# A change to a kernel

A Trainium2 kernel in raw Bass. Each change is traced through the code before it is run; then its result is given, and at the end why.

## The inputs

From the reference program:

~~~python
kernel_name = 'mk_gnn_ffn_d2_gnn_r8_1fa3ff'
~~~

The reference program's inputs, by name, type and shape:

~~~text
x: float32 [3750, 512]
src: int32 [60000]
dst: int32 [60000]
edge_type_8: int32 [60000]
edge_weight: float32 [60000]
L0_gnn_Wfc: float32 [8, 64, 512]
L0_gnn_Wa: float32 [8, 128]
L0_gnn_w1: float32 [256, 512]
L0_gnn_b1: float32 [256]
L0_gnn_w2: float32 [512, 256]
L0_gnn_b2: float32 [512]
L0_gnn_ln_g: float32 [512]
L0_gnn_ln_b: float32 [512]
L0_ffn_gate_weight: float32 [512, 16]
L0_ffn_w1: float32 [16, 512, 512]
L0_ffn_b1: float32 [16, 512]
L0_ffn_w2: float32 [16, 512, 512]
L0_ffn_b2: float32 [16, 512]
L1_gnn_W: float32 [512, 512]
L1_gnn_a_src: float32 [8, 64]
L1_gnn_a_dst: float32 [8, 64]
L1_gnn_et_emb: float32 [8, 8]
L1_gnn_ln_gamma: float32 [512]
L1_gnn_ln_beta: float32 [512]
L1_ffn_Wr: float32 [8, 512]
L1_ffn_br: float32 [8]
L1_ffn_W1: float32 [8, 512, 256]
L1_ffn_b1: float32 [8, 256]
L1_ffn_W2: float32 [8, 256, 512]
L1_ffn_b2: float32 [8, 512]
~~~

## The kernel

This version passes the check below. Parts that the changes do not touch are left out, as marked.

~~~python
from contextlib import ExitStack
import concourse.bass as bass
from concourse import mybir
F32 = mybir.dt.float32
BF16 = mybir.dt.bfloat16
I32 = mybir.dt.int32
ALU = mybir.AluOpType
ACT = mybir.ActivationFunctionType
AX = mybir.AxisListType.X
P = 128
N = 3750
D = 512
KC = D // P
NT = -(-N // P)
NPAD = NT * P
H, DH = 8, 64
E = 60000
CH = 16
GE = 256
J = GE // P
GC = 15
CL = GC * GE
EPAD = CH * CL
NG = EPAD // GE
NGR = -(-E // GE)
# ... lines 26 to 39 stand in the diff
OPEN = 4
SCALE_BLOCK = 16
SCALE_RING = 64
SLOTS = 8
LOOK = NT - SLOTS
RING = LOOK + 5
HD = D // 2
GP = NG // 2
WORD = 256
PAD_DST = NPAD - 1
EPS = 1e-5
BIG = 1.0e30
TB = 3
NB = NT // TB
BT = TB * P
DFF0 = 256
E0 = 16
CAP = N // E0 * 2
Q0 = 4
PQ = CAP // Q0
E1, DFF1 = 8, 256
F1 = DFF1 // P
# ... lines 62 to 68 stand in the diff
        self.eng, self.sem, self.base, self.k, self.i, self.per = eng, sem, 0, 0, None, 0
    def enter(self, i, per):
        self.base, self.k, self.i, self.per = self.base + self.k, 0, i, per
    def leave(self, rounds):
        assert self.k == self.per, (self.k, self.per)
        self.base, self.k, self.i = self.base + rounds * self.per, 0, None
    def __call__(self, ins):
        self.k += 1
        ins.then_inc(self.sem, 1)
        if self.i is None:
            self.eng.wait_ge(self.sem, self.base + self.k)
        else:
            self.eng.wait_ge(self.sem, self.i * self.per + (self.base + self.k))
def wait_here(eng, sem, value, passed):
    eng.wait_ge(sem, value)
    eng.sem_inc(passed, 1)
# ... lines 85 to 88 left out
def setup(k):
    nc = k.nc
    with ExitStack() as ctx:
        sem = lambda n: nc.alloc_semaphore(name="setup_" + n)
        sb = lambda n, s, d: ctx.enter_context(nc.sbuf_tensor("setup_" + n, s, d))
        consts_ready, chain_sem, pool_chain = sem("consts_ready"), sem("chain"), sem("pool_chain")
        gate_i = sb("gate_i", [P, 1], I32)
# ... lines 96 to 98 left out
        spread_at = sb("spread_at", [P, HT * H + P], F32)
        shifts = sb("shifts", [P, 30], I32)
        one_i = sb("one_i", [P, 30], I32)
        with nc.Block() as block:
            @block.gpsimd
            def _(pool):
# ... lines 105 to 107 left out
                g.iota(gate_i[:, :], pattern=[[0, 1]], base=0, channel_multiplier=1)
# ... lines 109 to 111 left out
                iota(spread_at[:, :], [[1, HT * H + P]], base=-HT * H)
                g.memset(one_i[:, :], 1)
                chain(g.iota(shifts[:, :], pattern=[[-1, 30]], base=29, channel_multiplier=0))
                pool.sem_inc(consts_ready, 1)
                g.memset(k.ones[:, :], 1.0)
                chain(g.memset(k.ident[:, :], 0.0))
                g.affine_select(out=k.ident[:, :], in_=k.ident[:, :], compare_op=ALU.not_equal, fill=1.0, base=0,
                                pattern=[[-1, P]], channel_multiplier=1)
                chain(g.memset(k.before[:, :], 1.0))
                g.affine_select(out=k.before[:, :], in_=k.before[:, :], compare_op=ALU.is_gt, fill=0.0, base=0,
                                pattern=[[1, P]], channel_multiplier=-1)
            @block.vector
            def _(dve):
                v = nc.vector
                chain = Chain(dve, chain_sem)
                v.memset(k.eps[:, :], EPS)
                v.memset(k.tiny[:, :], 1e-10)
                v.memset(k.zero_bf[:, :], 0.0)
                dve.wait_ge(consts_ready, 1)
# ... lines 131 to 137 stand in the diff
                v.tensor_scalar(k.valid[:, :], k.node[:, :], float(N), None, ALU.is_lt)
                chain(v.tensor_copy(pmod[:, :], pmod_i[:, :]))
                v.tensor_scalar(k.spread[:, :], spread_at[:, :], pmod[:, 0:1], None, ALU.is_equal)
                v.tensor_copy(k.kind[:, :], pmod[:, 0:1])
                v.tensor_copy(k.half_tile[:, 0:1], pmod[:, 1:2])
                v.tensor_scalar(k.half_tile[:, 1:2], pmod[:, 1:2], float(HT), None, ALU.add)
                v.tensor_scalar(k.head_sel[:, :], k.iota[:, 0:H], pmod[:, 0:1], None, ALU.is_equal)
                v.tensor_scalar(k.head_sel_t[:, :], q7[0:H, :], k.pid[0:H, 0:1], None, ALU.is_equal)
                v.tensor_scalar(k.chunk_sel[:, 1:CH + 1], k.iota[:, 0:CH], pmod[:, 1:2], None, ALU.is_equal)
def normalise(k, out, t):
    return k.nc.vector.tensor_scalar(out, k.x[:, t, :], k.mv[:, t, 0:1], k.rstd[:, bass.ds(t, 1)], ALU.subtract, ALU.mult)
def front(k, name, layer, I, w_dram, a_src_dram, a_dst_dram):
    nc = k.nc
    slope = 0.01 if layer == 0 else 0.2
    with ExitStack() as ctx:
        sem = lambda n: nc.alloc_semaphore(name=name + n)
        sb = lambda n, s, d: ctx.enter_context(nc.sbuf_tensor(name + n, s, d))
        e = sb("e", [P, CL], F32)
        d = sb("d", [P, CL], F32)
        edge = sb("edge", [P, 3, CL], F32)
        spread_out = k.alpha
        wide = sb("wide", [P, CL + 2], F32)
        TO = 16
        NOH = NG * J // TO
        bf_view = lambda at, n: e[:, at:at + n // 2].bitcast(BF16)
        oh_lo = bf_view(0, 2 * TO * P).rearrange("p (u t n) -> p u t n", u=2, t=TO)
        oh_hi = bf_view(TO * P, 2 * TO * NT).rearrange("p (u t n) -> p u t n", u=2, t=TO)
        dst_i, src_i = (e[:, TO * (P + NT) + n * NG * J:TO * (P + NT) + (n + 1) * NG * J].bitcast(I32) for n in range(2))
        part_i = d[:, 0:2 * NG * J].bitcast(I32).rearrange("p (a n) -> p a n", a=2)
        split = d[:, 2 * NG * J:3 * NG * J].bitcast(BF16).rearrange("p (a n) -> p a n", a=2)
        upper = d[:, 3 * NG * J:4 * NG * J]
        lo_hi = upper.bitcast(BF16).rearrange("p (a n) -> p a n", a=2)
        hist, first, dump, empty = (d[:, 4 * NG * J + n * NT:4 * NG * J + (n + 1) * NT] for n in range(4))
# ... lines 171 to 177 stand in the diff
        hn, a_b = (early[:, n * 2 * 2 * D:(n + 1) * 2 * 2 * D].bitcast(F32).rearrange("p (a d) -> p a d", a=2) for n in range(2))
        late_rows = edge[:, 2, 0:S].bitcast(BF16)
        row_slots = [a.rearrange("p (r n) -> p r n", r=2) for a in (early[:, :], late_rows)]
        onehot = w[:, :, :].rearrange("p c n -> p (c n)").bitcast(BF16).rearrange("p (u a n) -> p u a n", u=OH, a=2)
        masked = z
        hn_t = lambda c, at: (k.alpha[:, at] if c == KC - 1 else edge[:, c, at])
        bounds = edge[:, 0:2, :].rearrange("p a n -> p (a n)").bitcast(BF16).rearrange("p (a n) -> p a n", a=4)
        PREV, NEXT, TO_FIRST, TO_LAST = range(4)
        bn = sb("bn", [P, 2, SBT, 6], F32)
        table = sb("table", [P, 3, NT, H], BF16)
        s_src, s_dst_nodes = sb("s_src", [P, NT, H], F32), sb("s_dst", [P, NT, H], F32)
        room = d[:, KC * D:]
        rest = room[:, 0:NT * H].rearrange("p (t h) -> p t h", h=H)
        by_kind = room[:, NT * H:NT * H + P].rearrange("p (c h) -> p c h", h=H)
        et = room[:, NT * H + P:NT * H + P + H]
# ... lines 193 to 200 stand in the diff
        carry_sum = sb("carry_sum", [H, CH + 2], F32)
        flags = wide[:, 0:CL].bitcast(BF16).rearrange("p (a n) -> p a n", a=2)
        group_of = w[:, 0:2, 0:STEPS]
        if layer == 0:
            dst_rows = k.columns[0:GP, :, :].rearrange("p n j -> p (n j)")[:, 0:2 * GE].rearrange("p (a n) -> p a n", a=2)
        rows = sb("rows", [H, CH], F32)
        back = sb("back", [P, CH], F32)
        init = sb("init", [P, 1], F32)
        loaded, chain_sem, scan_chain = sem("loaded"), sem("chain"), sem("scan_chain")
        x_padded, x_loaded = sem("x_padded"), [sem(f"x_loaded{b}") for b in range(NT // SBT)]
        lists_loaded, dst_loaded, parts_ready, parts_stored = sem("lists_loaded"), sem("dst_loaded"), sem("parts_ready"), sem("parts_stored")
        filled, table_filled, onehots_made, onehots_used, hist_ready, ranks_ready, first_ready = (
            sem("filled"), sem("table_filled"), sem("onehots_made"), sem("onehots_used"), sem("hist_ready"), sem("ranks_ready"), sem("first_ready"))
        var_ready, std_ready, hn_ready, hn_turned, hn_t_ready = (
            sem("var_ready"), sem("std_ready"), sem("hn_ready"), sem("hn_turned"), sem("hn_t_ready"))
        wa_ready, scored, s_copied, s_stored, scattered, table_ready = (
            sem("wa_ready"), sem("scored"), sem("s_copied"), sem("s_stored"), sem("scattered"), sem("table_ready"))
        z_ready, z_copied, z_stored = sem("z_ready"), sem("z_copied"), [sem(f"z_stored{u}") for u in range(2)]
        gathered = [sem(f"gathered{n}") for n in range(GS * J)]
        turned, turn_copied = sem("turned"), sem("turn_copied")
        d_loaded = [sem(f"d_loaded{r}") for r in range(DR)]
        keys_loaded, tiles_loaded = ([sem(f"{n}_loaded{u}") for u in range(2)] for n in ("keys", "tiles"))
        onehot_ready, selected, mask_done, block_done = sem("onehot_ready"), sem("selected"), sem("mask_done"), sem("block_done")
        wide_loaded, bounds_ready, bounds_stored, bounds_loaded = (
            sem("wide_loaded"), sem("bounds_ready"), sem("bounds_stored"), sem("bounds_loaded"))
        kinds_loaded, kinds_ready, kinds_spread, mod_read = sem("kinds_loaded"), sem("kinds_ready"), sem("kinds_spread"), sem("mod_read")
        to_pe, from_pe, to_act, from_act = sem("to_pe"), sem("from_pe"), sem("to_act"), sem("from_act")
        back_pe, back_out, back_act = sem("back_pe"), sem("back_out"), sem("back_act")
        rows_loaded, columns_ready, columns_made, wide_read, flags_ready, logs_in, logs_out = (
            sem(n) for n in ("rows_loaded", "columns_ready", "columns_made", "wide_read", "flags_ready", "logs_in", "logs_out"))
# ... lines 231 to 241 stand in the diff
        turns_at = TURNS_AT[layer]
        turn_order = [turns_at[m] for m in sorted(turns_at)]
        with nc.Block() as block:
            @block.sync
            def _(sp):
                def load_x(b):
                    rows = I["x"] if layer == 0 else k.x_rows
                    last = NT // SBT - 1
                    full = SBT - 1 if layer == 0 and b == last else SBT
                    sp.dma_start(k.x[:, b * SBT:b * SBT + full, :],
                                 rows[b * SBT * P:(b * SBT + full) * P, :].rearrange("(t p) d -> p t d", p=P)).then_inc(x_loaded[b], 16)
                    if layer == 0 and b == last:
                        sp.wait_ge(x_padded, 1)
                        sp.dma_start(k.x[0:N - (NT - 1) * P, NT - 1, :], rows[(NT - 1) * P:N, :]).then_inc(x_loaded[b], 16)
                load_x(0)
# ... lines 257 to 261 left out
                if layer == 0:
# ... lines 263 to 265 left out
                    sp.dma_start(k.src_chunks[:, :], I["src_chunks"][:, G0 * J * CH:]).then_inc(lists_loaded, 16)
                    sp.dma_start(dst_rows.bitcast(I32), I["dst_list"][1:1 + EPAD].rearrange("(a g n) -> g a n", a=2, n=GE)).then_inc(rows_loaded, 16)
# ... lines 268 to 271 left out
                for c in range(CH):
                    rows = slice(c * H, (c + 1) * H)
# ... lines 274 to 282 left out
                keys, tiles = (a.rearrange("(c f) -> c f", c=CH)[:, 0:S] for a in (k.src_key, k.src_tile))
                def load_rows(c):
                    if c >= 2:
                        sp.wait_ge(onehot_ready, (c - 1) * TBLK)
                    sp.dma_start(row_slots[c % 2][:, 0, :], keys[c].partition_broadcast(P)).then_inc(keys_loaded[c % 2], 16)
                    if c >= 2:
                        sp.wait_ge(mask_done, (c - 1) * TBLK)
                    sp.dma_start(row_slots[c % 2][:, 1, :], tiles[c].partition_broadcast(P)).then_inc(tiles_loaded[c % 2], 16)
# ... lines 291 to 297 left out
                    if layer == 0 and n == 10:
                        sp.wait_ge(parts_stored, 32)
                        load_rows(0)
                    sp.wait_ge(z_copied, n + 1)
                    sp.dma_start(k.z_rows.rearrange("(t p) d -> t p d", p=P)[n], z[:, n % 2, :]).then_inc(z_stored[n % 2], 16)
                sp.wait_ge(z_ready, NT)
                load_rows(1)
                load_rows(2)
                load_rows(3)
                if layer == 1:
                    sp.dma_start(bounds, k.run_bounds.rearrange("a p n -> p a n")).then_inc(bounds_loaded, 16)
                for c in range(4, CH):
                    load_rows(c)
                if layer == 0:
                    sp.wait_ge(bounds_ready, 4)
                    sp.dma_start(k.run_bounds.rearrange("a p n -> p a n"), bounds).then_inc(bounds_stored, 16)
# ... lines 314 to 323 stand in the diff
                    nc.gpsimd.memset(k.x[:, NT - 1, :], 0.0).then_inc(x_padded, 1)
                    nc.gpsimd.memset(z[:, :, :], -BIG).then_inc(filled, 1)
                    pool.wait_ge(lists_loaded, 32)
                if layer == 0:
                    pool.wait_ge(s_stored, 16)
                else:
                    pool.wait_ge(s_copied, 2)
                for i in range(PICKS_BEFORE[layer]):
                    pick(i)
                if layer == 0:
                    pool.wait_ge(first_ready, 1)
                    pool.wait_ge(table_filled, 16)
                for n in range(NT):
                    pool.indirect_dma_start(k.first_scores[:, :], bass.IndirectOffsetOnAxis(k.first_edge[:, n:n + 1], 0),
                                            s_dst_nodes[:, n, :], None).then_inc(scattered, 16)
                if layer == 1:
                    pool.wait_ge(s_stored, 16)
                for i in range(PICKS_BEFORE[layer], GS):
                    pick(i)
            @block.vector
            def _(dve):
# ... lines 345 to 383 left out
                for part in range(3):
                    ins = v.tensor_copy(table[:, part], left)
                    if part < 2:
                        chain(ins)
                        chain(v.tensor_tensor(rest[:, :, :], left, table[:, part], ALU.subtract))
# ... lines 389 to 391 left out
                def make_bounds(step):
                    if step == 0:
                        dve.wait_ge(wide_loaded, 16 * CH)
                        chain(v.tensor_tensor(bounds[:, PREV, :], dst[:, 0:CL], dst[:, 1:CL + 1], ALU.is_equal))
                    elif step == 1:
                        chain(v.tensor_tensor(bounds[:, NEXT, :], dst[:, 2:CL + 2], dst[:, 1:CL + 1], ALU.is_equal))
# ... lines 398 to 408 left out
                if layer == 0:
                    dve.wait_ge(dst_loaded, 32)
                    v.tensor_single_scalar(part_i[:, 0, :], src_i, P - 1, ALU.bitwise_and)
                    v.tensor_scalar(upper, src_i, float(HT * P), None, ALU.is_ge)
                    chain(v.tensor_single_scalar(part_i[:, 1, :], src_i, 7, ALU.logical_shift_right))
                    v.scalar_tensor_tensor(split[:, 0, :], upper, float(P), part_i[:, 0, :], ALU.mult, ALU.add)
                    chain(v.scalar_tensor_tensor(split[:, 1, :], upper, -float(HT), part_i[:, 1, :], ALU.mult, ALU.add))
# ... lines 416 to 419 left out
                    lanes = k.ps[7][:, 0:P]
                    chain(v.tensor_copy(lanes, k.iota))
                    for b in range(NOH):
                        if b >= 2:
                            dve.wait_ge(onehots_used, b - 1)
                        at = slice(b * TO, b * TO + TO)
                        v.tensor_tensor(oh_lo[:, b % 2], bcast_last(lo_hi[:, 0, at], P), lanes.unsqueeze(1).to_broadcast([P, TO, P]), ALU.is_equal)
                        v.tensor_tensor(oh_hi[:, b % 2], bcast_last(lo_hi[:, 1, at], NT), lanes[:, 0:NT].unsqueeze(1).to_broadcast([P, TO, NT]),
                                        ALU.is_equal).then_inc(onehots_made, 1)
# ... lines 429 to 431 left out
                    v.tensor_scalar(empty, hist, 0.0, None, ALU.is_equal)
# ... lines 433 to 443 left out
                else:
                    dve.wait_ge(kinds_loaded, 16 * CH + 16)
                    v.tensor_tensor(by_kind[:, :, :], et[:, :].unsqueeze(1).to_broadcast([P, CH, H]), bcast_last(k.chunk_sel[:, 1:CH + 1], H), ALU.mult)
                    chain(v.tensor_scalar(e[:, :], e[:, :].bitcast(I32), k.kind[:, 0:1], None, ALU.is_equal))
# ... lines 448 to 456 left out
                if layer == 0:
                    v.memset(ck, 0.0)
                    v.tensor_scalar(freed, k.steps[:, :], 1.0, None, ALU.add)
                    chain(v.tensor_scalar(g256, k.steps[:, :], float(GE), float(GE), ALU.mult, ALU.add))
                for m in range(PICKS + 1):
                    if layer == 0 and 4 <= m < 4 + NT - 1:
                        count_ends(m - 4)
                    if layer == 0 and m == 4 + NT:
                        chain(v.tensor_copy(kg[0:1, 0:NT - 1], kt[0:1, 0:NT - 1]))
                        chain(v.tensor_tensor(kt[:, 0:NT - 1], kt[:, 0:NT - 1], k.tile_iota[:, 0:NT - 1], ALU.add))
                    if layer == 0 and 5 + NT <= m < 5 + NT + NT - 1:
                        count_steps(m - 5 - NT)
                    if layer == 0 and m >= 3 and m % 10 == 3:
                        make_bounds(m // 10)
                    if m < PICKS:
                        c, b = m // TBLK, m % TBLK
                        if b == 0:
                            dve.wait_ge(keys_loaded[c % 2], c // 2 * 16 + 16)
# ... lines 475 to 481 stand in the diff
                        if b == 0:
                            dve.wait_ge(tiles_loaded[c % 2], c // 2 * 16 + 16)
# ... lines 484 to 491 stand in the diff
                    v.tensor_scalar(base_row[0:1, :], ck[0:1, :], -float(P), None, ALU.mult)
                    v.tensor_scalar(k.tile_end[:, :], kt[0:1, 0:NT - 1], 1.0, None, ALU.add)
                    v.tensor_copy(k.group_freed[:, :], freed[0:1, 0:NGR])
                    chain(v.tensor_tensor(steps_f, k.steps[:, :], ck, ALU.subtract))
                    for a in range(2):
                        ins = v.tensor_scalar(group_of[0:GP, a, :], steps_f[0:GP, :], -float(a * GP), k.pid[0:GP, 0:1], ALU.add, ALU.is_equal)
                    ins.then_inc(columns_ready, 1)
                    chain(v.scalar_tensor_tensor(cmp[0:1, :], ck[0:1, :], float(WORD), steps_f[0:1, :], ALU.mult, ALU.add))
                    v.tensor_scalar(k.step_word[:, :], cmp[0:1, :], float(WORD + 1), None, ALU.add)
            @block.tensor
            def _(pe):
                def turn(n):
                    pe.wait_ge(hn_ready, n + 1)
                    if n >= 2:
                        pe.wait_ge(hn_t_ready, n - 1)
# ... lines 507 to 509 left out
                def score(g):
# ... lines 511 to 514 left out
                    for c in range(KC):
                        mm = nc.tensor.matmul(k.ps[2 + g % 2][0:2 * H, 0:len(tiles) * P], wa[:, c, :], hn_t(c, slice(tiles[0] * P, (tiles[-1] + 1) * P)),
                                              start=(c == 0), stop=(c == KC - 1))
                    mm.then_inc(scored, 1)
                def turn_scores(g):
                    pe.wait_ge(s_taken, g + 1)
                    for j, n in enumerate(group_tiles(g)):
                        mm = nc.tensor.transpose(k.ps[5][:, n * 2 * H:(n + 1) * 2 * H], s_t[:, g % 2, j * P:(j + 1) * P], k.ident[0:2 * H, 0:2 * H])
# ... lines 523 to 540 left out
                for n in range(NT):
                    if n + LEAD < NT:
                        turn(n + LEAD)
                    if n % SG == SG - 1 or n == NT - 1:
                        score(n // SG)
                        if n >= SG:
                            turn_scores(n // SG - 1)
                turn_scores(NSG - 1)
                for n in range(NT):
                    if n >= 2:
                        pe.wait_ge(z_copied, n - 1)
                    for c in range(KC):
                        mm = nc.tensor.matmul(k.ps[3 + n % 2][:, :], hn_t(c, slice(n * P, (n + 1) * P)), w[:, c, :], start=(c == 0), stop=(c == KC - 1))
# ... lines 554 to 569 left out
                parts = table[:, :, :, :].rearrange("p s (a t) h -> p s a (t h)", a=2)
                def turn_block(m):
                    kind, n = turn_order[m]
                    if kind == "g":
                        for j in range(J):
                            pe.wait_ge(gathered[n * J + j], 16 * CH)
                    else:
                        pe.wait_ge(d_loaded[n % DR], (n // DR + 1) * 32)
                    if m >= 1:
                        pe.wait_ge(turn_copied, m)
                    for j in range(J):
                        block_in = picked[:, picked_at(n, j)] if kind == "g" else g_d[:, n % DR, j, :]
                        mm = nc.tensor.transpose(k.ps[0][:, j * P:(j + 1) * P], block_in, k.ident[:, :])
                    mm.then_inc(turned, 1)
                for m in range(PICKS + 1):
                    if m < PICKS:
# ... lines 586 to 594 stand in the diff
                        turn_block(turn_order.index(turns_at[m]))
                    if m >= 1:
# ... lines 597 to 603 stand in the diff
                    for j in range(J):
                        out = k.ps[5 + j][:, 0:STEPS]
                        for a in range(2):
                            nc.tensor.matmul(out, dst_rows[:, a, j * P:(j + 1) * P], group_of[0:GP, a, :], start=(a == 0), stop=False)
                        mm = nc.tensor.matmul(out, k.ones[0:1, :], base_row[0:1, :], start=False, stop=True)
                    mm.then_inc(columns_made, 1)
            @block.scalar
            def _(act):
                first = k.first_scores[0:EPAD].rearrange("(c g j p) h -> g j p c h", c=CH, g=GC, j=J)
                def root(b):
                    act.wait_ge(var_ready, b + 1)
                    nc.scalar.activation(std[:, b * SBT:(b + 1) * SBT], k.mv[:, b * SBT:(b + 1) * SBT, 1], ACT.Sqrt, bias=k.eps[:, 0:1]).then_inc(std_ready, 1)
                def load_dst(n):
                    for j in range(J):
                        act.dma_start(g_d[:, n % DR, j, :].rearrange("p (c h) -> p c h", c=CH), first[n, j]).then_inc(d_loaded[n % DR], 16)
                def take_scores(g):
# ... lines 620 to 625 left out
                    nc.scalar.copy(s_t[:, g % 2, 0:w_], k.ps[2 + g % 2][0:2 * H, 0:w_]).then_inc(s_taken, 1)
                root(0)
                root(1)
                for n in range(NT):
                    at = slice(n * P, (n + 1) * P)
# ... lines 631 to 634 left out
                    nc.scalar.copy(edge[:, :, at], turned_x[:, 0:KC - 1, :])
                    nc.scalar.copy(k.alpha[:, at], turned_x[:, KC - 1, :]).then_inc(hn_t_ready, 1)
                    if n >= LEAD and (n - LEAD) % SG == SG - 1:
                        take_scores((n - LEAD) // SG)
                for g in range((NT - LEAD) // SG, NSG):
                    take_scores(g)
                for n in range(NT):
# ... lines 642 to 646 left out
                    nc.scalar.copy(z[:, n % 2, :], k.ps[3 + n % 2][:, :]).then_inc(z_copied, 1)
                act.wait_ge(z_ready, NT)
                if layer == 0:
                    act.wait_ge(first_ready, 1)
                else:
                    act.wait_ge(mod_read, MP)
                for m, (kind, n) in enumerate(turn_order):
                    if (kind, n) == ("d", 0):
                        act.wait_ge(scattered, 16 * NT)
                        for r in range(DR):
                            load_dst(r)
                    act.wait_ge(turned, m + 1)
                    out = d[:, block_cols(n)] if kind == "d" else e[:, block_cols(G0 + n)]
                    nc.scalar.copy(out, k.ps[0][:, 0:GE]).then_inc(turn_copied, 1)
                    if kind == "d" and n + DR < GC:
# ... lines 662 to 668 stand in the diff
        av = k.alpha[:, :].rearrange("p (c g j h) -> p c g j h", c=CH, g=GC, j=J)
        TURNS = GC * J
        TG = 4
        TGS = -(-TURNS // TG)
        TR = 4
        turns_of = lambda u: range(u * TG, min(TURNS, (u + 1) * TG))
        backwards_of, values_of = (False, False, True, False, True), (0, 0, 1, 2, 1)
        ag = av.rearrange("p c g j h -> p (g j) c h")
        def take_back(copy, u):
            own = turns_of(u)
            return copy(ag[:, own.start:own.stop, :, :], k.ps[2 + u % TR][:, 0:len(own) * P].rearrange("p (n c h) -> p n c h", c=CH, h=H))
        with nc.Block() as block:
            @block.sync
            def _(sp):
                sp.wait_ge(bounds_stored if layer == 0 else bounds_loaded, 16)
            @block.vector
            def _(dve):
# ... lines 686 to 745 left out
                for n in range(PIECES):
                    at = slice(n * PW, (n + 1) * PW)
# ... lines 748 to 755 left out
                for n in range(PIECES):
                    at = slice(n * PW, (n + 1) * PW)
                    v.scalar_tensor_tensor(total[:, at], far[:, at], init[:, 0:1], total[:, at], ALU.add, ALU.max).then_inc(logs_in, 1)
                for n in range(PIECES):
                    at = slice(n * PW, (n + 1) * PW)
# ... lines 761 to 767 left out
            def _(act):
# ... lines 769 to 773 left out
                for a, kind in enumerate((PREV, TO_FIRST)):
                    ins = nc.scalar.activation(flags[:, a, :], bounds[:, kind, :], ACT.Relu, bias=k.ones[:, 0:1])
                ins.then_inc(flags_ready, 1)
                for n in range(PIECES):
                    at = slice(n * PW, (n + 1) * PW)
                    act.wait_ge(to_act, n + 1)
                    nc.scalar.activation(spread_out[:, at], e[:, at], ACT.Exp).then_inc(from_act, 1)
                for n in range(PIECES):
                    at = slice(n * PW, (n + 1) * PW)
                    act.wait_ge(logs_in, n + 1)
                    shift = dict(bias=k.tiny[:, 0:1]) if layer == 1 else {}
                    nc.scalar.activation(spread_out[:, at], spread_out[:, at], ACT.Ln, **shift).then_inc(logs_out, 1)
                for n in range(PIECES):
                    at = slice(n * PW, (n + 1) * PW)
                    act.wait_ge(to_act, PIECES + n + 1)
                    nc.scalar.activation(e[:, at], e[:, at], ACT.Exp).then_inc(from_act, 1)
                for u in range(1, TGS, 2):
                    act.wait_ge(back_pe, turns_of(u)[-1] + 1)
                    take_back(nc.scalar.copy, u).then_inc(back_act, 1)
# ... lines 793 to 808 left out
def aggregate(k, name, layer):
    nc = k.nc
    with ExitStack() as ctx:
        sem = lambda n: nc.alloc_semaphore(name=name + n)
        sb = lambda n, s, d: ctx.enter_context(nc.sbuf_tensor(name + n, s, d))
        zg = sb("zg", [P, SLOTS, J, D], F32)
        onehot = sb("onehot", [P, RING, J, P], F32)
# ... lines 816 to 822 left out
        lanes = k.banks[:, OPEN + 1, 0:P]
        scales = k.banks[:, 6:8, :].rearrange("p b n -> p (b n)")
        slot = lambda g: (g + 1) % SLOTS
        with nc.Block() as block:
            @block.scalar
            def _(act):
                chain = Chain(act, act_chain)
                bank = lambda t: k.banks[:, (t + 1) % OPEN, :]
                def begin(t):
                    if layer == 0:
                        nc.scalar.copy(bank(t), k.zero_bf[:, 0:1].to_broadcast([P, D])).then_inc(zeroed, 1)
# ... lines 834 to 845 left out
                for t in range(NT):
# ... lines 847 to 850 left out
                    sums = dict(accum_out=total[:, t:t + 1]) if layer == 1 else {}
                    nc.scalar.activation(k.acc_all[:, t, :], bank(t), ACT.Copy, **sums).then_inc(evicted, 1)
# ... lines 853 to 857 left out
                if layer == 1:
                    nc.scalar.activation(squares, squares, ACT.Sqrt, bias=k.eps[:, 0:1], scale=1.0 / D).then_inc(std_ready, 1)
# ... lines 860 to 875 left out
            def _(dve):
# ... lines 877 to 881 left out
                def make_onehot(n):
                    if n >= RING:
                        dve.wait_ge(summed, n - RING + 1)
                    v.tensor_tensor(onehot[:, n % RING, :, :], lanes.unsqueeze(1).to_broadcast([P, J, P]), bcast_last(k.columns[:, n, :], P),
                                    ALU.is_equal).then_inc(onehot_ready, 1)
                if layer == 1:
                    v.scalar_tensor_tensor(shift, k.mv[:, :, 0], -1.0, k.rstd[:, :], ALU.mult, ALU.mult).then_inc(shift_ready, 1)
                v.tensor_copy(lanes, k.iota).then_inc(lanes_copied, 1)
# ... lines 890 to 914 left out
            def _(pe):
# ... lines 916 to 926 left out
                for n in range(STEPS):
# ... lines 928 to 930 left out
                    for j in range(J):
                        mm = nc.tensor.matmul(k.banks[:, bass.ds(bank, 1), :].rearrange("p a n -> p (a n)"), onehot[:, n % RING, j, :],
# ... lines 933 to 945 left out
        ins = v.bn_stats(stat[:, j, :], src[:, j, :])
    chain(ins)
    for j in range(TB):
        ins = v.bn_aggr(mv[:, j, :], stat[:, j, :])
# ... lines 950 to 953 left out
        ins = v.scalar_tensor_tensor(res[:, j, :], res[:, j, :], mv[:, j, 0:1], gain, ALU.subtract, ALU.mult)
# ... lines 955 to 959 left out
        ins = v.scalar_tensor_tensor(xt, res[:, j, :], std[:, j:j + 1], xt, ALU.mult, ALU.add)
# ... lines 961 to 963 left out
def renew(k, dve, chain, n, std2, std2_ready, shift, x_ready):
    v = k.nc.vector
    b = slice(n * TB, (n + 1) * TB)
# ... lines 967 to 969 left out
def root(k, act, out, var, var_ready, ready, n):
    act.wait_ge(var_ready, n + 1)
    k.nc.scalar.activation(out, var, ACT.Sqrt, bias=k.eps[:, 0:1]).then_inc(ready, 1)
# ... lines 973 to 976 left out
        ins = k.nc.scalar.activation(xn[:, j, :], k.x[:, t, :], ACT.Identity, bias=shift[:, t:t + 1], scale=k.rstd[:, t:t + 1])
    ins.then_inc(xn_ready, 1)
def finish_layer0(k, I):
    nc = k.nc
    name = "fin0_"
    with ExitStack() as ctx:
        sem = lambda n: nc.alloc_semaphore(name=name + n)
        sb = lambda n, s, d: ctx.enter_context(nc.sbuf_tensor(name + n, s, d))
# ... lines 985 to 1009 left out
        with nc.Block() as block:
            @block.sync
            def _(sp):
# ... lines 1013 to 1016 left out
                for n, a in enumerate(("L0_gnn_b2", "L0_gnn_ln_g", "L0_gnn_ln_b")):
# ... lines 1018 to 1063 left out
            def _(act):
# ... lines 1065 to 1073 left out
                def take(turned, n, out, at):
                    for j in range(TB):
                        act.wait_ge(turned, n * TB + (j + 1))
                        nc.scalar.copy(out[:, :, j * P:(j + 1) * P], k.ps[(at + j) % 2][:, :].rearrange("p (c n) -> p c n", c=KC)).then_inc(turn_copied, 1)
# ... lines 1078 to 1123 left out
            def _(pe):
                def turn(ready, turned, n, src, at):
                    pe.wait_ge(ready, n + 1)
                    for j in range(TB):
# ... lines 1128 to 1131 left out
                        mm.then_inc(turned, 1)
# ... lines 1133 to 1178 left out
def finish_layer1(k, I):
    nc = k.nc
    name = "fin1_"
    with ExitStack() as ctx:
        sem = lambda n: nc.alloc_semaphore(name=name + n)
        sb = lambda n, s, d: ctx.enter_context(nc.sbuf_tensor(name + n, s, d))
# ... lines 1185 to 1198 left out
        with nc.Block() as block:
            @block.sync
            def _(sp):
                for n, a in enumerate(("L1_gnn_ln_gamma", "L1_gnn_ln_beta")):
# ... lines 1203 to 1232 left out
            def _(act):
# ... lines 1234 to 1238 left out
                def take(n):
                    if n > 0:
                        act.wait_ge(scored, n)
                    for j in range(TB):
                        act.wait_ge(x_turned, n * TB + (j + 1))
                        nc.scalar.copy(x_t[:, :, j * P:(j + 1) * P], k.ps[j][:, :].rearrange("p (c n) -> p c n", c=KC)).then_inc(turn_copied, 1)
# ... lines 1245 to 1278 left out
def choose_tokens(k, I):
    nc = k.nc
    name = "choose_"
    with ExitStack() as ctx:
        sem = lambda n: nc.alloc_semaphore(name=name + n)
        sb = lambda n, s, d: ctx.enter_context(nc.sbuf_tensor(name + n, s, d))
# ... lines 1285 to 1306 left out
        with nc.Block() as block:
# ... lines 1308 to 1316 left out
            def _(dve):
# ... lines 1318 to 1355 left out
                chain(v.tensor_tensor(sel[:, 1, :, :], aff[:, :, :], level, ALU.is_equal))
# ... lines 1357 to 1375 left out
                v.tensor_copy(vals[:, :, :, 0], k.pid[:, 0:1].unsqueeze(2).to_broadcast([P, E0, NT]))
                v.tensor_copy(vals[:, :, :, 1], k.tile_iota[:, :].unsqueeze(1).to_broadcast([P, E0, NT]))
                for part in range(3):
                    chain(v.tensor_copy(vals[:, :, :, 2 + part], aff[:, :, :]))
                    chain(v.tensor_tensor(aff[:, :, :], aff[:, :, :], vals[:, :, :, 2 + part], ALU.subtract))
# ... lines 1381 to 1384 left out
                v.tensor_tensor(in_quarter[:, :, :, :].rearrange("p e t q -> p (e t) q"), bcast_last(flat(tmp_q), Q0),
                                k.iota[:, 0:Q0].unsqueeze(1).to_broadcast([P, W, Q0]), ALU.is_equal)
# ... lines 1387 to 1405 left out
def experts0(k, I):
# ... lines 1407 to 1410 left out
    with ExitStack() as ctx:
        sem = lambda n: nc.alloc_semaphore(name=name + n)
        sb = lambda n, s, d: ctx.enter_context(nc.sbuf_tensor(name + n, s, d))
# ... lines 1414 to 1423 left out
        part = sb("part", [PQ, 2, Q0], F32)
        chain_sem, turned, xg_t_ready, h_ready, h_done, y_ready, y_done = (
            sem(n) for n in ("chain", "turned", "xg_t_ready", "h_ready", "h_done", "y_ready", "y_done"))
# ... lines 1427 to 1432 left out
        assert F == Q0 and U == 2 and LISTING * U + AHEAD0 == E0 - 1
# ... lines 1434 to 1437 left out
        with nc.Block() as block:
# ... lines 1439 to 1472 left out
            def _(dve):
                v = nc.vector
                chain = Chain(dve, chain_sem)
                def place_list(n, b):
                    at = k.place[:, :, :].rearrange("p e t -> p (e t)")[:, bass.ds(n * NT, NT)]
                    v.tensor_tensor(placed[:, b], bcast_last(at, PQ), k.iota_bf[:, 0:PQ].unsqueeze(1).to_broadcast([P, NT, PQ]),
                                    ALU.is_equal).then_inc(placed_ready, 1)
                def read_list(n, b):
                    dve.wait_ge(list_copied, n + 1)
                    at = bass.ds(n * Q0, Q0)
                    v.tensor_tensor(part[:, 1, :], listed[:, b, :, 4], listed[:, b, :, 3], ALU.add)
                    chain(v.scalar_tensor_tensor(part[:, 0, :], listed[:, b, :, 1], float(P), listed[:, b, :, 0], ALU.mult, ALU.add))
                    v.tensor_tensor(gates[:, at], part[:, 1, :], listed[:, b, :, 2], ALU.add)
                    chain(v.tensor_copy(tokens[:, at], part[:, 0, :]))
# ... lines 1487 to 1521 left out
            def _(act):
                def take(n):
                    for q in range(Q0):
                        act.wait_ge(turned, n * Q0 + (q + 1))
                        nc.scalar.copy(xg_t[:, :, q * PQ:(q + 1) * PQ],
                                       k.ps[q][:, 0:KC * PQ].rearrange("p (c n) -> p c n", c=KC)).then_inc(xg_t_ready, 1)
                def take_list(n, bank, b):
                    act.wait_ge(list_summed, n + 1)
                    nc.scalar.copy(listed[:, b, :, :].rearrange("p q f -> p (q f)"), k.ps[bank][0:PQ, 0:Q0 * 5]).then_inc(list_copied, 1)
# ... lines 1531 to 1548 left out
            def _(pe):
                def turn(n, u, i, h_count):
                    pe.wait_ge(gathered[u], i * (16 * Q0) + 16 * Q0)
                    for q in range(Q0):
# ... lines 1553 to 1558 left out
                        mm.then_inc(turned, 1)
# ... lines 1560 to 1598 left out
        sb = lambda n, s, d: ctx.enter_context(nc.sbuf_tensor("exp0_" + n, s, d))
# ... lines 1600 to 1605 left out
def route1(k, I):
    nc = k.nc
    name = "route1_"
    with ExitStack() as ctx:
        sem = lambda n: nc.alloc_semaphore(name=name + n)
        sb = lambda n, s, d: ctx.enter_context(nc.sbuf_tensor(name + n, s, d))
# ... lines 1612 to 1644 left out
        with nc.Block() as block:
# ... lines 1646 to 1659 left out
            def _(dve):
# ... lines 1661 to 1686 left out
                for s in range(2):
                    ins = v.tensor_tensor(oh[:, s, :, :], expert, bcast_last(top_f[:, s, :], E1), ALU.is_equal)
# ... lines 1689 to 1720 left out
                chain(v.tensor_tensor(high, bcast_last(slot_bf[:, 1, :], MT), k.iota_bf[:, 0:MT].unsqueeze(1).to_broadcast([P, W2, MT]), ALU.is_equal))
                chain(v.tensor_scalar(named[:, :, 0, :], high, k.pid[:, 0:1], None, ALU.mult))
# ... lines 1723 to 1726 left out
                for b in range(PIECES):
                    at = slice(b * WB, (b + 1) * WB)
                    if b >= LOWS:
                        dve.wait_ge(low_taken, b - LOWS + 1)
                    v.tensor_tensor(low[:, b % LOWS, :, :], bcast_last(slot_bf[:, 0, at], P), k.iota_bf[:, :].unsqueeze(1).to_broadcast([P, WB, P]),
                                    ALU.is_equal).then_inc(low_ready, 1)
# ... lines 1733 to 1757 left out
def experts1(k, I):
    nc = k.nc
    name = "exp1_"
    with ExitStack() as ctx:
        sem = lambda n: nc.alloc_semaphore(name=name + n)
        sb = lambda n, s, d: ctx.enter_context(nc.sbuf_tensor(name + n, s, d))
# ... lines 1764 to 1769 left out
        turned, x_t_ready, g_ready, h_ready, gelu_done, h_turned, h_t_ready, y_ready, y_done, y_free, y_stored, passed = (
            sem(n) for n in ("turned", "x_t_ready", "g_ready", "h_ready", "gelu_done", "h_turned", "h_t_ready",
# ... lines 1772 to 1774 left out
        with nc.Block() as block:
# ... lines 1776 to 1786 left out
            def _(pool):
                for n in range(MT):
                    if n >= TB:
                        pool.wait_ge(turned, n + 1)
# ... lines 1791 to 1793 left out
            def _(dve):
                v = nc.vector
                def take(i):
                    for j in range(TB):
                        dve.wait_ge(turned, i * TB + (j + 1 + TB))
# ... lines 1799 to 1828 left out
            def _(pe):
                def turn(i):
                    for j in range(TB):
# ... lines 1832 to 1835 left out
                        mm.then_inc(turned, 1)
# ... lines 1837 to 1861 left out
                pe.sem_inc(turned, TB)
# ... lines 1863 to 1870 left out
        sb = lambda n, s: ctx.enter_context(nc.sbuf_tensor("exp1_" + n, s, F32))
# ... lines 1872 to 1875 left out
def combine1(k, out):
    nc = k.nc
    name = "combine_"
    with ExitStack() as ctx:
        sem = lambda n: nc.alloc_semaphore(name=name + n)
        sb = lambda n, s, d: ctx.enter_context(nc.sbuf_tensor(name + n, s, d))
# ... lines 1882 to 1922 left out
def build(nc, I, out):
    k = Core()
    k.nc = nc
    with ExitStack() as ctx:
        sb = lambda n, s, d: ctx.enter_context(nc.sbuf_tensor(n, s, d))
        k.banks = ctx.enter_context(nc.psum_tensor("bank", [P, 8, 512], F32))
        k.ps = [k.banks[:, b, :] for b in range(8)]
        dram = lambda n, s, d=F32: nc.dram_tensor(n, s, d, kind="Internal").ap()
        k.src_key = dram("src_key", (EPAD,), BF16)
        k.src_tile = dram("src_tile", (EPAD,), BF16)
        k.run_bounds = dram("run_bounds", (4, P, CL), BF16)
        k.z_rows = dram("z_rows", (NPAD, D))
        k.src_scores = dram("src_scores", (NPAD, H))
        k.first_scores = dram("first_scores", (EPAD + NPAD, H))
        k.x_rows = dram("x_rows", (NPAD, D))
        k.hn_rows = dram("hn_rows", (NPAD, D))
        k.slot_out = dram("slot_out", ((MT + 2) * P, D))
        k.x = sb("x", [P, NT, D], F32)
        k.ident = sb("ident", [P, P], F32)
        k.ones = sb("ones", [P, P], F32)
        k.before = sb("before", [P, P], F32)
        k.steps = sb("steps", [P, STEPS], F32)
        k.iota = k.steps[:, 0:P]
        k.iota_bf = sb("iota_bf", [P, P], BF16)
# ... lines 1947 to 1969 stand in the diff
        k.rstd = sb("rstd", [P, NT], F32)
        k.weights = sb("weights", [P, NT, 2], F32)
        k.token_slots = sb("token_slots", [P, NT + CB, 2], I32)
        k.slot_tokens = sb("slot_tokens", [P, MT], I32)
        k.tile_expert = sb("tile_expert", [1, MT], I32)
        k.slot_token = k.slot_tokens[0:PQ, 0:E0 * Q0].rearrange("p (e q) -> p e q", e=E0)
        k.slot_gate = sb("slot_gate", [PQ, E0, Q0], F32)
        def stage(run, *args):
            with nc.cleanup_on_exit():
                run(k, *args)
        stage(setup)
        for layer in range(2):
            w, a_src, a_dst = (("L0_gnn_WfcT", "L0_gnn_a_src", "L0_gnn_a_dst"), ("L1_gnn_WT", "L1_gnn_a_src", "L1_gnn_a_dst"))[layer]
            with ExitStack() as gnn:
                k.alpha = gnn.enter_context(nc.sbuf_tensor(f"alpha{layer}", [P, NG * J * H], F32))
# ... lines 1985 to 1996 left out
def kernel(**inputs):
# ... lines 1998 to 2004 left out
    by_group = lambda v: v.reshape(CH, GC, J, P).transpose(3, 0, 1, 2).reshape(P, -1)
    by_chunk = lambda v: v.reshape(CH, GC, J, P).transpose(3, 1, 2, 0).reshape(P, -1)
# ... lines 2007 to 2027 left out
    I = {n: nc.dram_tensor("in_" + n, v.shape, mb.dt.from_np(v.dtype), kind="ExternalInput").ap() for n, v in arrays.items()}
    out = nc.dram_tensor("out_x", (N, D), F32, kind="ExternalOutput").ap()
# ... lines 2030 to 2032 left out
~~~

## The check

Each version is built for the chip and then run in the instruction-level simulator with its race detector on. The run must end, and the outputs must be finite and agree with the reference within bounds. A version can fail by a data race, a semaphore race, a deadlock, NaN or inf, wrong values, a read of memory that it has not written, or a refusal by the build. The simulator fills memory that was never written with NaN and refuses most reads of bytes that still belong to an earlier tile.

## Change 1, to the kernel above

~~~diff
--- before.py
+++ after.py
@@ -26,14 +26,16 @@
 SB = 2 * GE
 TBLK = 5
 HD = D // 2
-GS = GC - 2 * TBLK
+GS = GC - 2 * TBLK + 1
+PB = GC - GS
+HELD = GS - 1
 SBT = 6
 LEAD = 4
 DR = 5
 PICKS = CH * TBLK
 PICKS_BEFORE = (3, 0)
-TURNS_AT = ({**{28 + 3 * n: ("d", n) for n in range(GC - 1)}, 72: ("d", GC - 1), **{m: ("g", i) for i, m in enumerate((4, 9, 14, 45, 65))}},
-            {**{4 + 4 * n: ("d", n) for n in range(GC - 1)}, 78: ("d", GC - 1), **{m: ("g", i) for i, m in enumerate((2, 7, 21, 37, 53))}})
+TURNS_AT = ({**{28 + 3 * n: ("d", n) for n in range(10)}, **{58 + 3 * n: ("d", 11 + n) for n in range(4)}, 76: ("d", 10), **{m: ("g", i) for i, m in enumerate((4, 9, 14, 45, 60, 70))}},
+            {**{4 + 4 * n: ("d", n) for n in range(10)}, **{44 + 4 * n: ("d", 11 + n) for n in range(4)}, 78: ("d", 10), **{m: ("g", i) for i, m in enumerate((2, 7, 21, 37, 53, 74))}})
 OH = 4
 HT = NT // 2
 STEPS = NGR + NT - 1
@@ -62,7 +64,7 @@
 MT = (2 * N + E1 * (P - 1)) // P
 CB = 6
 NEVER = 9999.0
-assert TBLK * 2 + GS == GC and all(len(a) == GC + GS for a in TURNS_AT) and HT * H <= P and HT * 2 == NT
+assert PB == 2 * TBLK - 1 and all(len(a) == GC + GS for a in TURNS_AT) and HT * H <= P and HT * 2 == NT
 assert NT % TB == 0 and MT % TB == 0 and NT % CB == 0 and NGR < WORD and GP <= P and J == 2 and PQ * Q0 == CAP and NG >= NGR and P * CH * GC * J == EPAD
 class Chain:
     def __init__(self, eng, sem):
@@ -131,7 +133,6 @@
                 v.tensor_single_scalar(pmod_i[:, 0:1], gate_i[:, :], H - 1, ALU.bitwise_and)
                 chain(v.tensor_single_scalar(pmod_i[:, 1:2], gate_i[:, :], 3, ALU.logical_shift_right))
                 v.tensor_copy(k.iota_bf[:, :], k.iota)
-                v.tensor_copy(k.pid[:, :], gate_i[:, :])
                 v.tensor_copy(k.lanes[:, 0:1], gate_i[:, :])
                 v.tensor_scalar(k.lanes[:, 1:2], k.node[:, 0:1], float(P), None, ALU.add)
                 v.tensor_tensor(k.bits[:, :], one_i[:, :], shifts[:, :], ALU.logical_shift_left)
@@ -171,7 +172,9 @@
         ck, cmp, freed, steps_f = (k.alpha[:, n * STEPS:(n + 1) * STEPS] for n in range(4))
         base_row = k.alpha[:, 4 * STEPS:5 * STEPS]
         kt, kg, g256 = k.alpha[:, 6 * STEPS:6 * STEPS + NT], k.alpha[:, 6 * STEPS + NT:6 * STEPS + 2 * NT], k.alpha[:, 7 * STEPS:8 * STEPS]
-        S = TBLK * SB
+        S = PB * GE
+        pick_cols = lambda b: slice(b * SB, min(S, (b + 1) * SB))
+        pick_width = lambda b: pick_cols(b).stop - b * SB
         early = sb("early", [P, 2 * S], BF16)
         w = sb("w", [P, KC, D], F32)
         z = sb("z", [P, 2, D], F32)
@@ -193,8 +196,8 @@
         spare = room[:, NT * H + P + H:]
         wa = spare[:, 0:KC * 2 * H].rearrange("p (c n) -> p c n", c=KC)
         incl, std = (spare[:, KC * 2 * H + n * NT:KC * 2 * H + (n + 1) * NT] for n in range(2))
-        picked = d[:, TBLK * SB:]
-        g_d = edge[:, 2, S:].rearrange("p (r j n) -> p r j n", r=DR, j=J)
+        picked = d[:, (GC - HELD) * GE:]
+        g_d = edge[:, 2, S:S + DR * GE].rearrange("p (r j n) -> p r j n", r=DR, j=J)
         cc = sb("cc", [P, 3, 2, CH], F32)
         pen = sb("pen", [P, 3], F32)
         carry = sb("carry", [H, CH + 2], F32)
@@ -231,11 +234,11 @@
         SG = 4
         NSG = -(-NT // SG)
         group_tiles = lambda g: range(g * SG, min(NT, (g + 1) * SG))
-        s_t = d[0:2 * H, TBLK * SB:TBLK * SB + 2 * SG * P].rearrange("s (u n) -> s u n", u=2)
+        s_t = d[0:2 * H, (GC - HELD) * GE:(GC - HELD) * GE + 2 * SG * P].rearrange("s (u n) -> s u n", u=2)
         s_taken, s_turned = sem("s_taken"), sem("s_turned")
-        G0 = 2 * TBLK
+        G0 = PB
         block_cols = lambda g: slice(g * GE, (g + 1) * GE)
-        picked_at = lambda i, j: slice((i * J + j) * P, (i * J + j + 1) * P)
+        picked_at = lambda i, j: slice((i % HELD * J + j) * P, (i % HELD * J + j + 1) * P)
         sums = [k.ps[n] for n in (7, 2, 3, 4, 1)]
         MP = -(-CL // 512)
         piece = lambda m: slice(m * 512, min(CL, (m + 1) * 512))
@@ -314,10 +317,12 @@
             @block.gpsimd
             def _(pool):
                 def pick(i):
+                    if i >= HELD:
+                        pool.wait_ge(turned, turn_order.index(("g", i - HELD)) + 1)
                     for j in range(J):
                         for c in range(CH):
                             n = (i * J + j) * CH + c
-                            at = (i * J + j) * P + c * H
+                            at = picked_at(i, j).start + c * H
                             pool.indirect_dma_start(picked[:, at:at + H], None, k.src_scores[:, :],
                                                     bass.IndirectOffsetOnAxis(k.src_chunks[:, n:n + 1], 0)).then_inc(gathered[i * J + j], 16)
                 if layer == 0:
@@ -475,7 +480,7 @@
                         if m >= OH:
                             dve.wait_ge(selected, m - OH + 1)
                         for half in range(2):
-                            ins = v.tensor_scalar(onehot[:, m % OH, half, :], row_slots[c % 2][:, 0, b * SB:(b + 1) * SB], k.lanes[:, half:half + 1], None, ALU.is_equal)
+                            ins = v.tensor_scalar(onehot[:, m % OH, half, 0:pick_width(b)], row_slots[c % 2][:, 0, pick_cols(b)], k.lanes[:, half:half + 1], None, ALU.is_equal)
                         ins.then_inc(onehot_ready, 1)
                     if m >= 1:
                         c, b, u = (m - 1) // TBLK, (m - 1) % TBLK, (m - 1) % 2
@@ -484,8 +489,9 @@
                         if m >= 3:
                             dve.wait_ge(block_done, m - 2)
                         dve.wait_ge(selected, m)
-                        v.scalar_tensor_tensor(masked[0:HT * H, u, :], row_slots[c % 2][0:HT * H, 1, b * SB:(b + 1) * SB], k.half_tile[0:HT * H, 0:1],
-                                               k.ps[5 + u][0:HT * H, :], ALU.is_equal, ALU.mult).then_inc(mask_done, 1)
+                        wide_b = pick_width(b)
+                        v.scalar_tensor_tensor(masked[0:HT * H, u, 0:wide_b], row_slots[c % 2][0:HT * H, 1, pick_cols(b)], k.half_tile[0:HT * H, 0:1],
+                                               k.ps[5 + u][0:HT * H, 0:wide_b], ALU.is_equal, ALU.mult).then_inc(mask_done, 1)
                 if layer == 0:
                     dve.wait_ge(rows_loaded, 16)
                     v.tensor_copy(dst_rows, dst_rows.bitcast(I32))
@@ -586,9 +592,10 @@
                         pe.wait_ge(onehot_ready, m + 1)
                         if m >= 2:
                             pe.wait_ge(mask_done, m - 1)
+                        wide_b = pick_width(m % TBLK)
                         for part in range(3):
                             for half in range(2):
-                                mm = nc.tensor.matmul(k.ps[5 + m % 2][0:HT * H, :], parts[:, part, half, :], onehot[:, m % OH, half, :],
+                                mm = nc.tensor.matmul(k.ps[5 + m % 2][0:HT * H, 0:wide_b], parts[:, part, half, :], onehot[:, m % OH, half, 0:wide_b],
                                                       start=(part == 0 and half == 0), stop=(part == 2 and half == 1))
                         mm.then_inc(selected, 1)
                     if m in turns_at:
@@ -597,7 +604,7 @@
                         c, b = (m - 1) // TBLK, (m - 1) % TBLK
                         pe.wait_ge(mask_done, m)
                         at = HT * H - c * H
-                        nc.tensor.matmul(sums[b], k.spread[0:HT * H, at:at + P], masked[0:HT * H, (m - 1) % 2, :],
+                        nc.tensor.matmul(sums[b][:, 0:pick_width(b)], k.spread[0:HT * H, at:at + P], masked[0:HT * H, (m - 1) % 2, 0:pick_width(b)],
                                          start=(c == 0), stop=(c == CH - 1)).then_inc(block_done, 1)
                 if layer == 0:
                     pe.wait_ge(columns_ready, 1)
@@ -662,7 +669,7 @@
                         load_dst(n + DR)
                 for b in range(TBLK):
                     act.wait_ge(block_done, (CH - 1) * TBLK + b + 1)
-                    nc.scalar.copy(e[:, b * SB:(b + 1) * SB], sums[b])
+                    nc.scalar.copy(e[:, pick_cols(b)], sums[b][:, 0:pick_width(b)])
         PIECES = 5
         PW = CL // PIECES
         PT = PW // P
@@ -1947,23 +1954,21 @@
         k.tile_iota = k.steps[:, 0:NT]
         k.node = sb("node", [P, NT], F32)
         k.valid = sb("valid", [P, NT], F32)
-        k.pid = sb("pid", [P, 1], F32)
-        k.lanes = sb("lanes", [P, 2], F32)
-        k.eps = sb("eps", [P, 1], F32)
+        small = sb("small", [P, 7], F32)
+        k.lanes, k.half_tile = small[:, 0:2], small[:, 2:4]
+        k.pid = k.lanes[:, 0:1]
+        k.eps, k.tiny, k.kind = (small[:, n:n + 1] for n in (4, 5, 6))
         k.bits = sb("bits", [P, 30], I32)
         k.head_sel = sb("head_sel", [P, H], F32)
         k.head_sel_t = sb("head_sel_t", [H, P], F32)
         k.chunk_sel = sb("chunk_sel", [P, CH + 1], F32)
-        k.kind = sb("kind", [P, 1], F32)
         k.spread = sb("spread", [P, HT * H + P], F32)
-        k.half_tile = sb("half_tile", [P, 2], F32)
         k.first_edge = sb("first_edge", [P, NT], I32)
         k.step_word = sb("step_word", [1, STEPS], I32)
         k.tile_end = sb("tile_end", [1, NT - 1], I32)
         k.group_freed = sb("group_freed", [1, NGR], I32)
         k.zero_bf = sb("zero_bf", [P, P], BF16)
         k.columns = sb("columns", [P, STEPS, J], F32)
-        k.tiny = sb("tiny", [P, 1], F32)
         k.src_groups = sb("src_groups", [P, NG * J], I32)
         k.src_chunks = sb("src_chunks", [P, GS * J * CH], I32)
         k.mv = sb("mv", [P, NT, 2], F32)
~~~

### Trace

1. The diff, hunk by hunk.
   - Constants: `GS` 5 to 6, new `PB` = 9, `HELD` = 5, new `TURNS_AT`; the assert follows.
   - Setup: the write of `k.pid` goes.
   - Front views: `S` 2560 to 2304, `pick_cols`, `pick_width`; `picked`, `g_d`, `s_t`, `G0`, `picked_at`.
   - Pool: `pick` waits on `turned` for i >= 5 and writes slot i % 5.
   - DVE, PE, ACT: the one-hot, select, mask, sum and final copy take `pick_width(b)`.
   - Build: `small` [P, 7] replaces six tensors; `k.pid` aliases `k.lanes[:, 0:1]`.

2. Constants. `GC` = 15, so GS = 15 - 10 + 1 = 6, PB = 9, HELD = 5. Layer 0 keys: d at 28, 31, ..., 55 (10 of them), 58, 61, 64, 67, 76; g at 4, 9, 14, 45, 60, 70. None coincide: 21 = GC + GS. Layer 1: d at 4, 8, ..., 40, then 44, 48, 52, 56, 78; g at 2, 7, 21, 37, 53, 74. Also 21 distinct. All lie below PICKS = 80, so every turn is issued. The assert PB == 2*5 - 1 holds.

3. Do the one-hot widths cover 2304 columns? `pick_cols(0..3)` are 512 wide, ending at 2048; `pick_cols(4)` is 2048:2304, width 256. `early` is 4608 bf16, split into two rows of 2304. `hn` and `a_b` view it up to 4096, inside. `late_rows` is `edge[:, 2, 0:2304]` as bf16, again 2 x 2304. `keys[c]` is sliced `0:S`, matching the slot width. At b = 4 the DVE writes `onehot[..., 0:256]`, PE reads those 256, writes `k.ps[5 + m % 2][0:120, 0:256]`, DVE masks the same 256 and PE sums into `sums[4][:, 0:256]` (bank 1). ACT copies only those 256. No column is read that was not written on that trip; an older trip's upper half in `masked` or `onehot` stays unread.

4. Accumulation in bank 1: start at c = 0, stop at c = 15, always over columns 0:256. The Trainium skill's PSUM page says the first flagged matmul clears the bits of the whole bank, and only this group uses bank 1 here, so the narrower output changes nothing.

5. Does `e` get filled without overlap? The one-hot part writes 0:2304. Gathered blocks go to `block_cols(9 + n)`, n = 0..5, so 2304 to 3840. Together exactly CL = 3840.
   Block g0 now writes `e[:, 2304:2560]`, where layer 0 earlier keeps `oh_hi` (2048..2528) and the head of `dst_i`. PE's one-hot matmuls feed the histogram, and ACT waits `first_ready` before the turn loop. Those matmuls also precede the turns on PE's own queue, and the Trainium skill's TensorE page says matmuls complete in program order; ACT then waits `turned`. In layer 1 ACT waits `mod_read` MP = 8, all pieces of `e`. Ordered on both layers.

6. Source indices: `I["src_chunks"][:, 9*2*16:]` leaves 480 - 288 = 192 columns; `k.src_chunks` is [P, GS*J*CH] = 192. `n = (i*J+j)*CH + c` reaches 191. `gathered` is a list of GS*J = 12. The shapes agree.

7. Ring of picked blocks. `picked = d[:, 2560:]`, 1280 wide, five slots of 256. i = 4 ends at 1280; i = 5 returns to 0:256. Can pick 5 overwrite block 0 before PE transposes it? `pool.wait_ge(turned, turn_order.index(("g", 0)) + 1)` waits for 1, since g0 is first in both orders. `turned` is incremented on the last of the two transposes, after both in-order reads. PE itself waited `gathered[0]` and `gathered[1]` for 256, so the old DMA writes have landed. The overwrite is ordered.

8. Deadlock through that wait? Layer 0: Pool issues picks 0, 1, 2, the scatters, then 3, 4, 5. PE's g0 at m = 4 needs only pick 0, and its turn index 0 waits on no copy. Layer 1: scatters, then 0..5; g0 at m = 2 needs pick 0. Pool's wait blocks only pick 5, needed by PE at 70 or 74. There is no cycle.

9. ACT's dst blocks share `d` with the slots: `d[:, block_cols(n)]` for n >= 10 is slot n - 10. Is each slot done by then?
   - Layer 0: slot 1 (g1 at 9) before d11 at 58; slot 2 (14) before 61; slot 3 (45) before 64; slot 4 (60) before 67; slot 0, second use g5 at 70, before d10 at 76.
   - Layer 1: 7 before 44; 21 before 48; 37 before 52; 53 before 56; 74 before 78.
   ACT waits `turned` for its own turn index, which follows the g turn in PE order. Pool's pick 5 writes slot 0 only and PE waited for it before turn g5. Every pair is closed.

10. dst loads out of order. `g_d` is `edge[:, 2, 2304:3584]`, five slots, clear of `late_rows`. ACT preloads 0..4 and after turn n loads n + 5: d5 loads 10 into slot 0, d9 loads 14 into slot 4. PE then uses 11, 12, 13, 14, 10; each waits `d_loaded[n % 5]` for (10//5 + 1)*32 = 96. Each semaphore serves one slot with one pair in flight, and nothing refills slot 0 before d10, since 11 + 5 exceeds GC. `turn_copied` still counts in `turn_order`, which ACT enumerates identically.

11. `s_t` starts at (15 - 5)*256 = 2560 as before and runs to 3584. The `spare` views end at 2424 + 64 + 60 = 2548, below it. Picks still follow `s_stored` or `s_copied`.

12. `k.pid` has no write of its own. Who writes its bytes? `v.tensor_copy(k.lanes[:, 0:1], gate_i[:, :])` stores the same partition index, fp32, before `chain(v.tensor_copy(pmod...` which precedes the first printed read in `head_sel_t`. `small` columns 0:2, 2:4, 4, 5, 6 are disjoint, and `eps`, `tiny`, `kind`, `half_tile` keep their writers. Fp32 columns are 4-byte aligned; slicing a view again, as in `k.kind[:, 0:1]`, is ordinary. Whether an unprinted line rewrites any of these names cannot be seen.

13. Space: `src_chunks` grows by 32 x 4 = 128 B per partition, `small` takes 28 B against 32 B in six tensors, and `early` shrinks by 1024 B during the front. The growth outside the front is about 124 B before any padding, and the total cannot be formed.

14. Weighing: no race, hang or shape fault follows. The riskiest access is pick 5's DMA into slot 0, closed by Pool's wait on `turned`, with d10's late copy closed by its place after g5. Some doubt remains over unprinted uses of `GS`, `SB` or `k.pid`, and over space. The forecast is a pass.

Verdict before the run: it passes the check (chance of passing: 86 in 100).

### Result

The version passed the check. It also gave the right result on a Trainium2 chip.

## Why change 1 passed

A near version failed with a data race:

~~~text
RaceCondition: Single-core race (core 0)
WRITE(front0_d) without proper synchronization with prior op WRITE(front0_d) which is Activation instruction #15, but this WRITE is only synchronized with Activation instructions through #14.
Prior Instruction I-3785 : ACT Activation wait:S[front0_var_ready]>=3 out=[dt.float32@front0_d_set+2530:[[3840, 128], [1, 6]]] in=[dt.float32@mv_set+25:[[60, 128], [2, 6]], dt.float32@small_set+4:[[7, 128], [1, 1]], 1, 0] func=ActivationFunctionType.Sqrt  update:S[front0_std_ready]++1
[cut]
~~~

From that version to this one:

~~~diff
--- before.py
+++ after.py
@@ -29,4 +29,5 @@
 GS = GC - 2 * TBLK + 1
 PB = GC - GS
+HELD = GS - 1
 SBT = 6
 LEAD = 4
@@ -34,6 +35,6 @@
 PICKS = CH * TBLK
 PICKS_BEFORE = (3, 0)
-TURNS_AT = ({**{28 + 3 * n: ("d", n) for n in range(GC - 1)}, 72: ("d", GC - 1), **{m: ("g", i) for i, m in enumerate((4, 9, 14, 45, 60, 70))}},
-            {**{4 + 4 * n: ("d", n) for n in range(GC - 1)}, 78: ("d", GC - 1), **{m: ("g", i) for i, m in enumerate((2, 7, 21, 37, 53, 74))}})
+TURNS_AT = ({**{28 + 3 * n: ("d", n) for n in range(10)}, **{58 + 3 * n: ("d", 11 + n) for n in range(4)}, 76: ("d", 10), **{m: ("g", i) for i, m in enumerate((4, 9, 14, 45, 60, 70))}},
+            {**{4 + 4 * n: ("d", n) for n in range(10)}, **{44 + 4 * n: ("d", 11 + n) for n in range(4)}, 78: ("d", 10), **{m: ("g", i) for i, m in enumerate((2, 7, 21, 37, 53, 74))}})
 OH = 4
 HT = NT // 2
@@ -196,5 +197,5 @@
         wa = spare[:, 0:KC * 2 * H].rearrange("p (c n) -> p c n", c=KC)
         incl, std = (spare[:, KC * 2 * H + n * NT:KC * 2 * H + (n + 1) * NT] for n in range(2))
-        picked = d[:, PB * GE:]
+        picked = d[:, (GC - HELD) * GE:]
         g_d = edge[:, 2, S:S + DR * GE].rearrange("p (r j n) -> p r j n", r=DR, j=J)
         cc = sb("cc", [P, 3, 2, CH], F32)
@@ -234,9 +235,9 @@
         NSG = -(-NT // SG)
         group_tiles = lambda g: range(g * SG, min(NT, (g + 1) * SG))
-        s_t = d[0:2 * H, PB * GE:PB * GE + 2 * SG * P].rearrange("s (u n) -> s u n", u=2)
+        s_t = d[0:2 * H, (GC - HELD) * GE:(GC - HELD) * GE + 2 * SG * P].rearrange("s (u n) -> s u n", u=2)
         s_taken, s_turned = sem("s_taken"), sem("s_turned")
         G0 = PB
         block_cols = lambda g: slice(g * GE, (g + 1) * GE)
-        picked_at = lambda i, j: slice((i * J + j) * P, (i * J + j + 1) * P)
+        picked_at = lambda i, j: slice((i % HELD * J + j) * P, (i % HELD * J + j + 1) * P)
         sums = [k.ps[n] for n in (7, 2, 3, 4, 1)]
         MP = -(-CL // 512)
@@ -317,8 +318,10 @@
             def _(pool):
                 def pick(i):
+                    if i >= HELD:
+                        pool.wait_ge(turned, turn_order.index(("g", i - HELD)) + 1)
                     for j in range(J):
                         for c in range(CH):
                             n = (i * J + j) * CH + c
-                            at = (i * J + j) * P + c * H
+                            at = picked_at(i, j).start + c * H
                             pool.indirect_dma_start(picked[:, at:at + H], None, k.src_scores[:, :],
                                                     bass.IndirectOffsetOnAxis(k.src_chunks[:, n:n + 1], 0)).then_inc(gathered[i * J + j], 16)
~~~

The riskiest place is the front of the region of `d` that `picked` and `s_t` share. `std` is the third slice of `spare`: 2048 + 376 + 64 + 30 = 2518, ending at 2548. The passing version has `picked = d[:, (GC - HELD) * GE:]` and `s_t` from the same column, 10 * 256 = 2560, clear of it.

The near version began both at `PB * GE` = 2304, over `std`. Its message names the prior write, I-3785: the Sqrt into `front0_d` at 2530, six wide, which is `std` for the third batch (2518 + 12). The later write is not printed; likely it is a score copy into `s_t` or a pick into `picked`, both of which cover that column. The deciding rule, from the message, is that two writes to the same SBUF bytes need synchronization.

Starting at 2560 leaves five slots for six picks. The sixth reuses slot 0 under `pool.wait_ge(turned, turn_order.index(("g", i - HELD)) + 1)`, after PE has transposed block 0. The new `TURNS_AT` puts ("d", 10), whose result lands on slot 0, after ("g", 5) in both layers. A version with five slots for six picks but without that wait or order: not run.

The trace in hindsight. Step 11 decided it: `s_t` from 2560, the `spare` views ending at 2548, which rules out exactly the overlap that the near version had; steps 7 and 9 close the slot reuse that the five slots bring. Recounted: 21 turns per layer, 192 source columns, e filled to 3840, slot 0 used by g5 at 70 and 74 before d10 at 76 and 78. Step 4's claim that only this group uses bank 1 rests partly on left-out lines, as do the other uses in step 12; step 13 left the space total open. The pass settles that the build fits and that the unprinted uses of `GS` and `k.pid` did no visible harm.

To carry over. When a buffer view that shares a tensor with other views is moved or resized, work out the end of the neighbouring views in columns, and where a ring then has fewer slots than blocks, find the wait that frees each reused slot.
